# A change to a kernel

A Trainium2 kernel in raw Bass. Each change is traced through the code before it is run; then its result is given, and at the end why.

## The inputs

From the reference program:

~~~python
kernel_name = 'mk_gnn_resnorm_d4_gnn_r32_20a787'
~~~

The reference program's inputs, by name, type and shape:

~~~text
x: float32 [6250, 64]
src: int32 [100000]
dst: int32 [100000]
edge_attr_32: float32 [100000, 32]
edge_type_2: int32 [100000]
L0_gnn_relation_emb: float32 [2, 64]
L0_gnn_att_w: float32 [128, 1]
L0_gnn_att_b: float32 [1]
L0_gnn_W_w: float32 [64, 64]
L0_gnn_W_b: float32 [64]
L1_gnn_W_std: float32 [64, 64]
L1_gnn_a_src_std: float32 [64]
L1_gnn_a_dst_std: float32 [64]
L1_gnn_b_std: float32 [64]
L1_gnn_W_skip: float32 [128, 64]
L1_gnn_a_src_skip: float32 [64]
L1_gnn_a_dst_skip: float32 [64]
L1_gnn_b_skip: float32 [64]
L2_gnn_Wq: float32 [64, 64]
L2_gnn_bq: float32 [64]
L2_gnn_Wk: float32 [64, 64]
L2_gnn_bk: float32 [64]
L2_gnn_Wf: float32 [64, 64]
L2_gnn_bf: float32 [64]
L3_gnn_Wq: float32 [3, 64, 64]
L3_gnn_Wk: float32 [3, 64, 64]
L3_gnn_Wv: float32 [3, 64, 64]
L3_gnn_Wo: float32 [3, 64, 64]
L3_gnn_We: float32 [3, 32, 4]
L3_gnn_Wem: float32 [3, 160, 32]
L3_gnn_bem: float32 [3, 32]
L3_gnn_gn: float32 [3, 64]
L3_gnn_bn: float32 [3, 64]
L3_gnn_ge: float32 [3, 32]
L3_gnn_be: float32 [3, 32]
~~~

## The kernel

This version passes the check below. Parts that the changes do not touch are left out, as marked.

~~~python
from contextlib import ExitStack, contextmanager
import math
import numpy as np
import concourse.bass as bass
from concourse import mybir
F32 = mybir.dt.float32
I32 = mybir.dt.int32
BF16 = mybir.dt.bfloat16
ALU = mybir.AluOpType
ACT = mybir.ActivationFunctionType
AX = mybir.AxisListType
P = 128
N, E, D, DE, NH = 6250, 100000, 64, 32, 4
C = -(-N // P)
NP = P * C
K = 28
CHUNKS = 28
KT = K * CHUNKS
EP = P * KT
LOOPS = CHUNKS // 2
BIG = 1.0e30
REP = 4
ACC_ROWS = 2 * NP + P
E_ROWS = EP + 1 + P
B_ROWS = EP + NP
assert EP >= E and NP > N and KT % K == 0
class Link:
    def __init__(self, eng, sem, base=0):
        self.eng, self.sem, self.base, self.n = eng, sem, base, 0
    def __call__(self, ins):
        self.n += 1
        ins.then_inc(self.sem, 1)
        self.eng.wait_ge(self.sem, self.base + self.n)
def scratch(nc, name, shape, dtype=F32):
    return nc.sbuf_tensor(f"{name}_{nc.next_id()}", shape, dtype)
class Signals(dict):
    def __init__(self, nc, ctx, prefix, names, pairs):
        self.all = []
        for n in names.split():
            self[n] = ctx.enter_context(nc.semaphore(prefix + n))
            self.all.append(self[n])
        for n in pairs.split():
            self[n] = [ctx.enter_context(nc.semaphore(f"{prefix}{n}{i}")) for i in range(2)]
            self.all += self[n]
def words(shapes):
    return sum(math.prod(shape[1:]) for shape in shapes.values())
# ... lines 47 to 59 left out
def runs(numbers):
    out = []
    for n in sorted(numbers):
        if out and n == out[-1][1] + 1:
            out[-1][1] = n
        else:
            out.append([n, n])
    return out
class Phase:
    def __init__(self, nc, ctx):
        self.nc, self.ctx, self.opened, self.sems = nc, ctx, ExitStack(), []
    def signals(self, names, pairs="", prefix=""):
        made = Signals(self.nc, self.ctx, prefix, names, pairs)
        self.sems += made.all
        return made
    def sbuf(self, name, shape, dtype=F32):
        return self.ctx.enter_context(scratch(self.nc, name, shape, dtype))
    def shared(self, name, first, then):
        piece = self.sbuf(name, [P, max(words(first), words(then))])
        return views(piece, first), views(piece, then)
    def psum(self, name, shape):
        return self.ctx.enter_context(self.nc.psum_tensor(f"{name}_{self.nc.next_id()}", shape, F32))
    def block(self, drained=True):
        return self.opened.enter_context(self.nc.Block(no_gpsimd_drain=not drained))
@contextmanager
def phase(nc):
    with ExitStack() as ctx:
        s = Phase(nc, ctx)
        with s.opened:
            yield s
        with nc.Block(no_gpsimd_drain=True) as block:
            @block.gpsimd
            def _(gp):
                gp.dma_reset()
                for first, last in runs(h.num for h in s.sems):
                    gp.sem_clear(range(first, last + 1))
def node_rows(dram):
    return dram.rearrange("(c p) w -> p c w", p=P)
def table_rows(dram):
    return dram.rearrange("(p c) w -> p c w", p=P)
def edge_rows(dram):
    return dram[0:EP, :].rearrange("(p k) w -> p k w", p=P)
def edge_rows_after(dram, n):
    return dram[n:EP + n, :].rearrange("(p k) w -> p k w", p=P)
def offset(ap):
    return bass.IndirectOffsetOnAxis(ap=ap, axis=0)
def bc(ap, n):
    return ap.unsqueeze(len(ap.shape)).to_broadcast([*ap.shape, n])
def mid(ap, n):
    return ap.unsqueeze(1).to_broadcast([ap.shape[0], n, ap.shape[1]])
def flat(ap):
    return ap.rearrange("p a b -> p (a b)")
MASK_ROWS = 16
def mask_rows(bank):
    return bank[:, 0:MASK_ROWS * K].rearrange("p (f k) -> p f k", k=K)
def start_tiles():
    work = {n: [P, KT + 2] for n in ("dst_i", "dst_f", "lo_i", "lo_f", "hi_f", "src_i", "typ_i", "work", "kpos")}
    halves = dict(lo_hot=[P, 2, P, K // 2], hi_hot=[P, 2, C, K // 2], iota_w=[P, P, K // 2])
    later = dict(earlier=[P, K, P], sums=[P, 2, K, D])
    return (work, later), (halves, dict(pairs=[P, 2, K, P]))
def start(nc, g, a):
    with phase(nc) as ph:
        tables, hots = start_tiles()
        work, later = ph.shared("work", *tables)
        halves, pairs = ph.shared("hots", *hots)
        later.update(pairs)
        later["b_rows"] = ph.sbuf("b_rows", [P, 2, K, D])[:]
        banks = ph.psum("banks", [P, 8, 512])[:]
        ph.now = ph.block(drained=False)
        ready = prepare(nc, g, a, ph, banks, work, halves, later["b_rows"])
        layer0_edges(nc, g, a, ph, banks, later, ready)
def prepare(nc, g, a, ph, banks, tiles, halves, b_rows):
# ... lines 132 to 162 left out
    LOADS = 7
# ... lines 164 to 202 left out
    def _(gp):
        gp.iota(iota_i[:], [[1, P]], base=0, channel_multiplier=0).then_inc(s["pool_link"], 1)
        gp.iota(pcol_i[:], [[0, 1]], base=0, channel_multiplier=1).then_inc(s["pool_link"], 1)
        gp.iota(ncol_i[:], [[P, C]], base=0, channel_multiplier=1).then_inc(s["pool_link"], 1)
        gp.iota(row_i[:], [[1, C]], base=0, channel_multiplier=C).then_inc(s["pool_link"], 1)
        gp.iota(kpos, [[1, KT]], base=0, channel_multiplier=KT).then_inc(s["pool_link"], 1)
        gp.wait_ge(s["dst_loaded"], 16)
        for k in range(K):
            gp.indirect_dma_start(b_rows[:, 0, k, :], None, g.d_x[:, :],
                                  offset(dst_i[:, 1 + k:2 + k])).then_inc(s["first_rows"], 16)
        gp.wait_ge(s["first_rows"], 16 * K)
# ... lines 214 to 267 left out
        def table_row(out, ids, lo, lo_f, hi_f):
            link(nc.vector.tensor_scalar(lo, ids, P - 1, None, ALU.bitwise_and))
            link(nc.vector.tensor_tensor(hi_f, ids, lo, ALU.subtract))
            link(nc.vector.tensor_scalar(lo_f, lo, float(C), None, ALU.mult))
            link(nc.vector.scalar_tensor_tensor(out, hi_f, 1.0 / P, lo_f, ALU.mult, ALU.add))
# ... lines 273 to 337 left out
def layer0_edges(nc, g, a, ph, banks, tiles, ready):
    BANK = 8
    SG = [(k, min(k + BANK, K)) for k in range(0, K, BANK)]
    KG = [(k, k + 4) for k in range(0, K, 4)]
    SG_BANKS = len(SG)
    SPREAD = [(f, f + MASK_ROWS) for f in range(0, D, MASK_ROWS)]
# ... lines 344 to 346 left out
    b_rows, pairs, earlier, sums = (tiles[n] for n in "b_rows pairs earlier sums".split())
# ... lines 348 to 363 left out
    PER = K // REP
    LINKS = 6
    @block.sync
    def _(sp):
        sp.dma_start(relw[:], a["rel_rows"].partition_broadcast(P)).then_inc(s["loaded"], 16)
        sp.dma_start(att_b[:], a["att_b"].partition_broadcast(P)).then_inc(s["loaded"], 16)
        sp.wait_ge(s["x_spread"], 16 * C)
        with sp.Fori(0, LOOPS) as t:
            for b in range(2):
                cols = bass.ds((2 * t + b) * K, K)
                sp.wait_ge(s["b_turned"], 2 * t + b + 1)
                sp.dma_start(b_rows[:, 1 - b], edge_rows_after(g.d_b64, K)[:, cols, :]).then_inc(s["b_loaded"][1 - b], 16)
# ... lines 376 to 462 left out
        def turn_b(chunk, b, loads):
            nc.scalar.copy(mask_rows(ps_same[b])[:, :, 1:], mid(g.same[:, bass.ds(chunk * K + 1, K - 1)], MASK_ROWS))
            act.wait_ge(s["b_loaded"][b], 16 * loads)
            nc.scalar.copy(b_f[:, b], b_rows[:, b].rearrange("p k f -> p f k")).then_inc(s["b_turned"], 1)
# ... lines 467 to 502 left out
                        gp.wait_ge(added[b][r], 16 * (PER * t + k // REP + 1))
                    else:
                        gp.wait_ge(added[1 - b][r], 16 * (PER * (t + b) + 1))
                    gp.sem_inc(s["pool_steps"], 1)
                    gp.indirect_dma_start(g.d_acc[r][:, :], offset(idx[:, b, k:k + 1]), sums[:, b, k, :], None,
                                          compute_op=ALU.add).then_inc(added[b][r], 16)
        for r in range(REP):
            for b in range(2):
                gp.wait_ge(added[b][r], 16 * (PER * LOOPS + 1))
        gp.wait_ge(s["x_spread"], 16 * C)
NG = 7
GC = C // NG
GROUPS = [(j * GC, (j + 1) * GC) for j in range(NG)]
COLS = {"gat": 4}
PICKED = max(COLS.values())
AHEAD = 0
STEPS = AHEAD + CHUNKS
SETS = 7
SET = C // SETS
assert SETS * SET == C
def edge_tiles(kind, update=False, clear=None, **_):
    X = COLS.get(kind, 0)
    H = NH if kind == "multi" else 1
    R = D + 2 * H
    TW = {"gat": D + 2, "dot": 2 * D, "multi": 2 * D + DE if update else 2 * D}[kind]
    BW = {"gat": 1, "dot": D, "multi": D + DE if update else D}[kind]
    EW = DE if kind == "multi" else 1
    tiles = dict(b_rows=[P, K, BW], b_f=[P, 2, BW, K], values=[P, 2, R, K], state=[P, 2, K, R],
                 prod=[P, K, D if kind != "gat" else 1], e_rows=[P, 2, K, EW],
                 e_T=[P, K // 4 if kind == "multi" else 1, P], sq=[P, K, EW],
                 zeros=[P, K if clear is not None else 1, 96])
    if kind == "multi":
        tiles.update(em_rows=[P, 1, K, EW], em_out=[P, K, EW])
    if X:
        tiles.update(hot=[P, 2, X, SETS, P], keys=[P, 2, X, P], found=[P, X, SET, TW])
    return dict(rows=[P, 2, K, TW]), tiles
def widen_maxima(nc, out, maxima, width, heads):
    nc.vector.tensor_copy(out[:, 0:width].rearrange("p (h d) -> p h d", h=heads), bc(maxima, width // heads))
    return nc.vector.tensor_copy(out[:, width:width + heads], maxima)
def edges(nc, g, ph, banks, rows, tiles, ready, kind, a=None, update=False, clear=None):
    H = NH if kind == "multi" else 1
    FZ = D + H
    R = FZ + H
    table = {"gat": g.d_t66, "dot": g.d_t128, "multi": g.d_t160 if update else g.d_t128}[kind]
    TW = table.shape[1]
    v0 = TW - D if kind != "gat" else 0
    k0 = TW - 2 * D
    spread = {"gat": g.d_b1, "dot": g.d_b64, "multi": g.d_b96 if update else g.d_b64}[kind]
    BW = spread.shape[1]
    seed0 = D + 1 if kind == "gat" else 0
    states = g.d_e72 if kind == "multi" else g.d_e66
    multi = kind == "multi"
    EW = DE if multi else 1
    G4 = K // 4
    HALVES = ((0, 4), (4, G4))
    MR = min(BW, MASK_ROWS)
    PARTS = BW // MR
    PW = MR
    HF = D // H
    if multi:
        FR = HF // 2
        SCANS = [(h * HF + f, h * HF + f + FR, h * FR) for h in range(H) for f in range(0, HF, FR)]
    else:
        FR = FZ // 2 + 1
        SCANS = [(0, FR, 0), (FR, FZ, 0)]
    FA = SCANS[len(SCANS) // 2 - 1][1]
    LINES = [(k, k + K // 4) for k in range(0, K, K // 4)]
    X = COLS.get(kind, 0)
    KG = K - X
    s = ph.signals("pool_steps sp_steps we_read state_init dve_link logits_done exps_done loaded e_turned e_copied "
                   "we_product we_ready em_copied norm_filled pre_ready gelu_done centred squared var_ready rooted tail_saved "
                   "b_loaded b_turned spread_done mask_ready factors_wide states_done states_turned zeros_set "
                   "states_half tails_wide tails_turned join_link tails_shifted tails_exp tails_joined tails_given "
                   "hot_made cols_done cols_taken first_copied first_link",
                   "idx_ready e_loaded gathered rows_used stored e_ready e_stored keys_loaded em_loaded em_stored", "edge_")
    rows = rows["rows"]
    b_rows, b_f, values, state, prod, e_rows, e_T, sq, zeros = (
        tiles[n] for n in "b_rows b_f values state prod e_rows e_T sq zeros".split())
    idx = ph.sbuf("idx", [P, 2, K], I32)
    given = ph.sbuf("given", [P, FZ])
    maxima = ph.sbuf("maxima", [P, H, K + 1])
    logits = ph.sbuf("logits", [P, H, K])
    factors = ph.sbuf("factors", [P, 2, H, K])
    first_f = ph.sbuf("first_f", [P, H])
    stat = ph.sbuf("stat", [P, 2, K])
    w_cat = ph.sbuf("w_cat", [P, 16 + P])
    we_rows = ph.sbuf("we_rows", [P, K, NH])
    gs = ph.sbuf("gs", [P, 2, DE])
    prime = ph.sbuf("prime", [1, 5])
    wide = ph.sbuf("tail_maxima", [P, FZ])
    mx, sm = ph.sbuf("mx", [FZ, P + 1]), ph.sbuf("sm", [FZ, P + 1])
    fac = ph.sbuf("fac", [FZ, 2, P])
    if X:
        member = ph.sbuf("member", [P, X, SET])
        hot, keys, found = tiles["hot"], tiles["keys"], tiles["found"]
        first_rows = g.row.rearrange("p (s c) -> p s c", c=SET)[:, :, 0]
        ps_first = banks[:, 0, 0:SETS]
        ps_cols = [banks[:, 1 + i, 0:SET * TW] for i in range(X)]
    ps_eT, ps_em, ps_both, ps_same, ps_w, ps_keep = (
        banks[:, 0], banks[:, 1:3], banks[:, 1:4], banks[:, 5, 256:] if X else banks[:, 4], banks[:, 5], banks[:, 6:8])
    same_w = ps_same[:, 0:MR * K].rearrange("p (f k) -> p f k", k=K)
    weights = ps_w[:, 0:H * K].rearrange("p (h k) -> p h k", k=K)
    keep_z = ps_w[:, H * K:2 * H * K].rearrange("p (h k) -> p h k", k=K)
    keep = flat(ps_keep)[:, 0:(H * FR if multi else FR) * K].rearrange("p (f k) -> p f k", k=K)
    ps_t, ps_b = banks[:, 3, 0:2 * P], banks[:, 3, 2 * P:2 * P + 2 * FZ]
    THIRDS = [(i, q, min(q + 3, G4)) for i, q in enumerate(range(0, G4, 3))]
    def product(i, q0, q1):
        return ps_both[:, i, 0:(q1 - q0) * (16 + P)].rearrange("p (q x) -> p q x", x=16 + P)
    em_rows, em_out = (tiles[n] for n in ("em_rows", "em_out")) if multi else (None, None)
    norm = ps_em.rearrange("p a x -> p (a x)")[:, 0:K * DE].rearrange("p (k f) -> p k f", f=DE)
    def e_columns(b, q):
        return e_rows[:, b, 4 * q:4 * q + 4, :].rearrange("p k f -> p (k f)")
    block = ph.now
    def pairs(eng, body):
        with eng.Fori(0, LOOPS - 1 if X else LOOPS) as t:
            for b in range(2):
                body(t, b, True)
        if X:
            for b in range(2):
                body(LOOPS - 1, b, False)
    def step_keys(n):
        return g.d_key[bass.ds((n - 1) * X * P, X * P)].partition_broadcast(P)
    @block.sync
    def _(sp):
        if multi:
            sp.dma_start(w_cat[:], a["w_cat"]).then_inc(s["loaded"], 16)
            if not update:
                sp.dma_start(g.d_em[EP:EP + K, :], g.d_edge[0:K, :]).then_inc(s["em_stored"][1], 16)
            if update:
                sp.dma_start(em_rows[:, 0], edge_rows(g.d_em)[:, 0:K, :]).then_inc(s["em_loaded"][0], 16)
                sp.dma_start(gs[:], a["e_norm"].partition_broadcast(P)).then_inc(s["loaded"], 16)
        for n in range(1, AHEAD + 4 if X else 1):
            if n > 2:
                sp.wait_ge(s["hot_made"], X * (n - 2))
            sp.dma_start(keys[:, n % 2], step_keys(n)).then_inc(s["keys_loaded"][n % 2], 16)
        if clear is not None:
            sp.wait_ge(s["zeros_set"], 1)
        sp.wait_ge(ready["spread_done"], 16 * C)
        for c in range(2):
            if c:
                sp.wait_ge(s["b_turned"], c)
            sp.dma_start(b_rows[:], edge_rows(spread)[:, c * K:c * K + K, :]).then_inc(s["b_loaded"], 16)
        def one(t, b, more):
            chunk = 2 * t + b
            cols = bass.ds(chunk * K, K)
            if multi:
                if update:
                    sp.wait_ge(s["e_stored"][b], 16 * (t + 1))
                sp.sem_inc(s["sp_steps"], 1)
                sp.dma_start(e_rows[:, b], edge_rows(g.d_edge)[:, cols, :]).then_inc(s["e_loaded"][b], 16)
            sp.wait_ge(s["b_turned"], chunk + 2)
            sp.dma_start(b_rows[:], edge_rows_after(spread, 2 * K)[:, cols, :]).then_inc(s["b_loaded"], 16)
            if update:
                sp.sem_inc(s["sp_steps"], 1)
                sp.wait_ge(s["norm_filled"], chunk + 1)
                sp.dma_start(em_rows[:, 0], edge_rows_after(g.d_em, K)[:, cols, :]).then_inc(s["em_loaded"][0], 16)
            if X and more:
                sp.sem_inc(s["sp_steps"], 1)
                sp.wait_ge(s["hot_made"], X * (chunk + AHEAD + 2))
                sp.dma_start(keys[:, b], step_keys(chunk + AHEAD + 4)).then_inc(s["keys_loaded"][b], 16)
            if clear is not None:
                sp.dma_start(edge_rows(clear)[:, cols, :], zeros[:]).then_inc(s["e_stored"][b], 16)
            if kind == "dot":
                sp.dma_start(edge_rows(g.d_edge)[:, cols, :],
                             edge_rows(a["edge_pad"])[:, cols, :]).then_inc(s["e_stored"][b], 16)
        pairs(sp, one)
        if multi and not update:
            sp.wait_ge(s["em_stored"][1], 16)
        if update:
            sp.wait_ge(s["em_loaded"][0], 16 * (CHUNKS + 1))
        if kind == "dot" or clear is not None:
            for b in range(2):
                sp.wait_ge(s["e_stored"][b], 16 * LOOPS)
    @block.gpsimd
    def _(gp):
        def gather(t, b, columns):
            gp.wait_ge(s["rows_used"][b], t + 1)
            gp.wait_ge(s["idx_ready"][b], t + 1)
            gp.sem_inc(s["pool_steps"], 1)
            for k in range(columns):
                gp.indirect_dma_start(rows[:, b, k, :], None, table[:, :],
                                      offset(idx[:, b, k:k + 1])).then_inc(s["gathered"][b], 16)
        if X:
            gather(0, 0, KG - X * AHEAD)
            gather(0, 1, KG)
        with gp.Fori(1 if X else 0, LOOPS) as t:
            for b in range(2):
                gather(t, b, KG)
        gp.wait_ge(ready["spread_done"], 16 * C)
        gp.wait_ge(ready["seeded"], 16)
        gp.wait_ge(s["gathered"][0], 16 * (KG * LOOPS - X * AHEAD))
        gp.wait_ge(s["gathered"][1], 16 * KG * LOOPS)
    @block.scalar
    def _(act):
        def turn_e(n):
            for half, (q0, q1) in enumerate(HALVES):
                act.wait_ge(s["e_turned"], 2 * n + half + 1)
                nc.scalar.copy(flat(e_T[:, q0:q1, :]), ps_eT[:, 0:(q1 - q0) * P]).then_inc(s["e_copied"], 1)
        def widen_mask(start):
            nc.scalar.copy(same_w[:, :, 1:], mid(g.same[:, bass.ds(start + 1, K - 1)], MR)).then_inc(s["mask_ready"], 1)
        def save_product(chunk, cols):
            act.wait_ge(s["em_stored"][0], 16 * (chunk + 1))
            act.wait_ge(s["we_product"], chunk + 1)
            for i, q0, q1 in THIRDS:
                cp = nc.scalar.copy(we_rows[:, 4 * q0:4 * q1, :].rearrange("p (q k) h -> p q (k h)", k=4),
                                    product(i, q0, q1)[:, :, 0:16])
            cp.then_inc(s["we_ready"], 1)
            for i, q0, q1 in THIRDS:
                cp = nc.scalar.copy(em_out[:, 4 * q0:4 * q1, :].rearrange("p (q k) f -> p q k f", k=4),
                                    product(i, q0, q1)[:, :, 16:].rearrange("p q (k f) -> p q k f", k=4))
            cp.then_inc(s["em_copied"], 1)
            act.wait_ge(s["em_copied"], chunk + 2)
            act.dma_start(edge_rows(g.d_em)[:, cols, :], em_out[:]).then_inc(s["em_stored"][0], 16)
        def turn_b(chunk, b):
            act.wait_ge(s["b_loaded"], 16 * (chunk + 1))
            nc.scalar.copy(b_f[:, b], b_rows[:].rearrange("p k f -> p f k")).then_inc(s["b_turned"], 1)
        for b in range(2):
            act.dma_start(prime[0:1, b:b + 1], g.d_x[0:1, 0:1]).then_inc(s["stored"][b], 16)
            if update:
                act.dma_start(prime[0:1, 2 + b:3 + b], g.d_x[0:1, 0:1]).then_inc(s["e_stored"][b], 16)
        if multi:
            act.dma_start(prime[0:1, 4:5], g.d_x[0:1, 0:1]).then_inc(s["em_stored"][0], 16)
        act.wait_ge(s["state_init"], 1)
        widen_mask(0)
        for b in range(2):
            turn_b(b, b)
        if update:
            act.wait_ge(s["spread_done"], PARTS + 1)
            widen_mask(K)
        def one(t, b, more):
            chunk = 2 * t + b
            cols = bass.ds(chunk * K, K)
            if not update:
                act.wait_ge(s["spread_done"], (PARTS + 1) * (chunk + 1))
                widen_mask((chunk + 1) * K)
            if multi and not update:
                turn_e(chunk)
            if update:
                act.wait_ge(s["pre_ready"], chunk + 1)
                nc.scalar.activation(norm, norm, ACT.Gelu_apprx_tanh).then_inc(s["gelu_done"], 1)
                act.wait_ge(s["centred"], chunk + 1)
                nc.scalar.activation(sq[:], norm, ACT.Square).then_inc(s["squared"], 1)
                act.wait_ge(s["var_ready"], chunk + 1)
                nc.scalar.activation(stat[:, 1], stat[:, 1], ACT.Sqrt).then_inc(s["rooted"], 1)
                turn_e(chunk)
                act.wait_ge(s["e_ready"][b], t + 1)
                act.dma_start(edge_rows(g.d_edge)[:, cols, :], e_rows[:, b]).then_inc(s["e_stored"][b], 16)
            if update:
                act.wait_ge(s["spread_done"], (PARTS + 1) * (chunk + 2))
                widen_mask((chunk + 2) * K)
            if multi:
                save_product(chunk, cols)
            act.wait_ge(s["logits_done"], chunk + 1)
            nc.scalar.activation(weights, factors[:, 1], ACT.Exp)
            if multi:
                nc.scalar.activation(keep_z[:, :, 1:], factors[:, 0, :, 1:], ACT.Exp)
            nc.scalar.activation(first_f[:], factors[:, 0, :, 0], ACT.Exp).then_inc(s["exps_done"], 1)
            for h in range(H):
                wide = nc.scalar.activation(keep[:, h * FR:(h + 1) * FR, 1:], mid(factors[:, 0, h, 1:], FR), ACT.Exp)
            wide.then_inc(s["factors_wide"], 1)
            act.wait_ge(s["spread_done"], (PARTS + 1) * (chunk + 1) + 1)
            turn_b(chunk + 2, b)
            act.wait_ge(s["stored"][b], 16 * (t + 1))
            act.wait_ge(s["states_half"], chunk + 1)
            nc.scalar.copy(state[:, b, :, 0:FA], values[:, b, 0:FA, :].rearrange("p f k -> p k f"))
            act.wait_ge(s["states_done"], chunk + 1)
            nc.scalar.copy(state[:, b, :, FA:], values[:, b, FA:, :].rearrange("p f k -> p k f")).then_inc(s["states_turned"], 1)
            act.wait_ge(s["states_turned"], chunk + 3)
            act.dma_start(edge_rows(states)[:, cols, :], state[:, b]).then_inc(s["stored"][b], 16)
        pairs(act, one)
        act.wait_ge(s["tails_shifted"], 1)
        nc.scalar.activation(flat(fac[:]), flat(fac[:]), ACT.Exp).then_inc(s["tails_exp"], 1)
        for b in range(2):
            act.wait_ge(s["stored"][b], 16 * (LOOPS + 1))
            if update:
                act.wait_ge(s["e_stored"][b], 16 * (LOOPS + 1))
        if multi:
            act.wait_ge(s["em_stored"][0], 16 * (CHUNKS + 1))
    @block.tensor
    def _(pe):
        def columns(n, place, first=False):
            for i in range(X):
                if not first:
                    pe.wait_ge(s["cols_taken"], X * (n - 2) + i + 1)
                pe.wait_ge(s["hot_made"], X * (n - 1) + i + 1)
                for j in range(SETS):
                    mm = nc.tensor.matmul(ps_cols[i], hot[:, place, i, j, :],
                                          flat(g.proj[:, j * SET:(j + 1) * SET, :]),
                                          start=j == 0, stop=j == SETS - 1)
                mm.then_inc(s["cols_done"], 1)
        if X:
            pe.wait_ge(ready["result_copied"], ready["copied"])
            columns(1, 1, True)
            for n in range(2, AHEAD + 3):
                columns(n, n % 2)
            with pe.Fori(0, LOOPS - 1) as t:
                for b in range(2):
                    columns(2 * t + b + AHEAD + 3, 1 - b)
        def join_tails():
            pe.wait_ge(s["tails_wide"], 1)
            nc.tensor.transpose(ps_t[0:FZ, 0:P], g.tail[:, 0:FZ], g.ident[:])
            nc.tensor.transpose(ps_t[0:FZ, P:2 * P], wide[:], g.ident[:]).then_inc(s["tails_turned"], 1)
            pe.wait_ge(s["tails_joined"], 1)
            nc.tensor.transpose(ps_b[:, 0:FZ], sm[:, 0:P], g.ident[0:FZ, 0:FZ])
            nc.tensor.transpose(ps_b[:, FZ:2 * FZ], mx[:, 0:P], g.ident[0:FZ, 0:FZ]).then_inc(s["tails_given"], 1)
        if not multi:
            join_tails()
            return
        pe.wait_ge(s["loaded"], 16 * (2 if update else 1))
        def turn(n, b):
            for half, (q0, q1) in enumerate(HALVES):
                if half:
                    pe.wait_ge(s["e_copied"], 2 * n + 1)
                for q in range(q0, q1):
                    mm = nc.tensor.transpose(ps_eT[:, (q - q0) * P:(q - q0 + 1) * P],
                                             e_columns(b, q), g.ident[:])
                mm.then_inc(s["e_turned"], 1)
        def sums(chunk, b, round_):
            pe.wait_ge(s["em_copied"], chunk + 1)
            pe.wait_ge(s["spread_done"], (PARTS + 1) * (chunk + 1))
            for i, (q0, q1) in enumerate(HALVES):
                nc.tensor.matmul(ps_em[:, i, 0:(q1 - q0) * P], g.ident[:],
                                 b_f[:, b, D:D + DE, 4 * q0:4 * q1].rearrange("p f k -> p k f"), start=True, stop=False)
            pe.wait_ge(s["em_loaded"][0], 16 * (chunk + 1))
            for i, (q0, q1) in enumerate(HALVES):
                mm = nc.tensor.matmul(ps_em[:, i, 0:(q1 - q0) * P], g.ident[:], em_rows[:, 0, 4 * q0:4 * q1, :],
                                      start=False, stop=False)
            mm.then_inc(s["norm_filled"], 1)
            pe.wait_ge(s["gathered"][b], 16 * KG * (round_ + 1))
            for i, (q0, q1) in enumerate(HALVES):
                mm = nc.tensor.matmul(ps_em[:, i, 0:(q1 - q0) * P], g.ident[:], rows[:, b, 4 * q0:4 * q1, 0:DE],
                                      start=False, stop=True)
            mm.then_inc(s["pre_ready"], 1)
        with pe.Fori(0, LOOPS) as t:
            for b in range(2):
                chunk = 2 * t + b
                if update:
                    sums(chunk, b, t)
                    pe.wait_ge(s["e_ready"][b], t + 1)
                else:
                    pe.wait_ge(s["e_loaded"][b], 16 * (t + 1))
                turn(chunk, b)
                pe.wait_ge(s["em_copied"], chunk + 1)
                for i, q0, q1 in THIRDS:
                    for q in range(q0, q1):
                        if q % 4 == 0:
                            pe.wait_ge(s["e_copied"], 2 * chunk + q // 4 + 1)
                        mm = nc.tensor.matmul(ps_both[:, i, (q - q0) * (16 + P):(q - q0 + 1) * (16 + P)], e_T[:, q, :], w_cat[:],
                                              start=True, stop=True)
                mm.then_inc(s["we_product"], 1)
        join_tails()
    LINKS = {"gat": 6, "dot": 7, "multi": 12 if update else 6}[kind] + (2 if X else 0)
    @block.vector
    def _(v):
        def one_hots(place, loads):
            v.wait_ge(s["keys_loaded"][place], 16 * loads)
            for i in range(X):
                nc.vector.tensor_tensor(hot[:, place, i], mid(keys[:, place, i, :], SETS), bc(ps_first, P),
                                        ALU.is_equal).then_inc(s["hot_made"], 1)
        def pick(n, out, link):
            link(nc.vector.tensor_tensor(member[:], mid(g.iota[:, 0:SET], X), bc(g.in_set[:, n - 1, :], SET), ALU.is_equal))
            for i in range(X):
                v.wait_ge(s["cols_done"], X * (n - 1) + i + 1)
                nc.vector.tensor_tensor(found[:, i], ps_cols[i].rearrange("p (c w) -> p c w", w=TW),
                                        bc(member[:, i], TW), ALU.mult).then_inc(s["cols_taken"], 1)
            v.wait_ge(s["cols_taken"], X * n)
            link(nc.vector.tensor_reduce(out, found.rearrange("p x c w -> p x w c"), AX.X, ALU.add))
        for b in range(2):
            nc.vector.tensor_copy(idx[:, b], g.src[:, b * K:b * K + K]).then_inc(s["idx_ready"][b], 1)
        for b in range(2):
            v.sem_inc(s["rows_used"][b], 1)
        if X:
            nc.vector.tensor_copy(ps_first, first_rows).then_inc(s["first_copied"], 1)
            v.wait_ge(s["first_copied"], 1)
            v.wait_ge(ready["result_copied"], ready["copied"])
            one_hots(1, 1)
            one_hots(0, 1)
            link = Link(v, s["first_link"])
            for n in range(AHEAD):
                pick(n + 1, rows[:, 0, KG - X * (AHEAD - n):K - X * (AHEAD - n), :], link)
                one_hots((n + 3) % 2, (n + 4) // 2)
        v.wait_ge(ready["spread_done"], 16 * C)
        v.wait_ge(ready["seeded"], 16)
        if clear is not None:
            nc.vector.memset(zeros[:], 0.0).then_inc(s["zeros_set"], 1)
        nc.vector.memset(maxima[:], -BIG)
        nc.vector.memset(values[:, 1], 0.0)
        nc.vector.memset(keep[:, :, 0:1], 0.0)
        if multi:
            nc.vector.memset(keep_z[:, :, 0:1], 0.0)
        nc.vector.memset(same_w[:, :, 0:1], 0.0).then_inc(s["state_init"], 1)
        for b in range(2):
            v.sem_inc(s["states_turned"], 1)
        v.sem_inc(s["we_read"], 1)
        v.sem_inc(s["em_copied"], 1)
        v.wait_ge(s["state_init"], 1)
        if update:
            v.wait_ge(s["loaded"], 32)
        def spread_part(chunk, b, start, i, before):
            if i == 0:
                v.wait_ge(s["b_turned"], chunk + 1)
                first = b_f[:, b, :, 0]
                nc.vector.scalar_tensor_tensor(first, before, g.same[:, bass.ds(start, 1)], first,
                                               ALU.mult, ALU.add).then_inc(s["spread_done"], 1)
                v.wait_ge(s["spread_done"], (PARTS + 1) * chunk + 1)
                v.wait_ge(s["mask_ready"], chunk + 1)
            part = flat(b_f[:, b, i * PW:(i + 1) * PW, :])
            mask = ps_same[:, 0:PW * K]
            nc.vector.tensor_tensor_scan(part, mask, part, 0.0, ALU.mult, ALU.add).then_inc(s["spread_done"], 1)
        for i in range(PARTS):
            spread_part(0, 0, 0, i, g.seed[:, seed0:seed0 + BW])
        if X:
            pick(AHEAD + 1, rows[:, 0, KG:K, :], link)
            one_hots((AHEAD + 3) % 2, (AHEAD + 4) // 2)
        def one(t, b, more):
            chunk = 2 * t + b
            link = Link(v, s["dve_link"], chunk * LINKS)
            G, B, V = rows[:, b], b_f[:, b].rearrange("p f k -> p k f"), values[:, b]
            cut_c = g.cut[:, bass.ds(chunk * K, K)]
            def spread_next(i):
                spread_part(chunk + 1, 1 - b, (chunk + 1) * K, i, b_f[:, b, :, K - 1])
            v.wait_ge(s["spread_done"], (PARTS + 1) * (chunk + 1))
            v.wait_ge(s["gathered"][b], 16 * (KG * (t + 1) - (X * AHEAD if b == 0 else 0)))
            nc.vector.tensor_copy(idx[:, b], g.src[:, bass.ds((chunk + 2) * K, K)]).then_inc(s["idx_ready"][b], 1)
            if update:
                e = e_rows[:, b]
                spread_next(0)
                spread_next(1)
                v.wait_ge(s["gelu_done"], chunk + 1)
                v.wait_ge(s["e_loaded"][b], 16 * (t + 1))
                link(nc.vector.tensor_tensor(norm, norm, e, ALU.add))
                link(nc.vector.tensor_reduce(stat[:, 0], norm, AX.X, ALU.add))
                nc.vector.scalar_tensor_tensor(norm, bc(stat[:, 0], DE), -1.0 / DE, norm,
                                               ALU.mult, ALU.add).then_inc(s["centred"], 1)
                spread_next(2)
                v.wait_ge(s["squared"], chunk + 1)
                link(nc.vector.tensor_reduce(stat[:, 1], sq[:], AX.X, ALU.add))
                nc.vector.tensor_scalar(stat[:, 1], stat[:, 1], 1.0 / DE, 1e-5, ALU.mult, ALU.add).then_inc(s["var_ready"], 1)
                v.wait_ge(s["centred"], chunk + 1)
                link(nc.vector.tensor_tensor(norm, norm, mid(gs[:, 0], K), ALU.mult))
                v.wait_ge(s["rooted"], chunk + 1)
                link(nc.vector.reciprocal(stat[:, 1], stat[:, 1]))
                link(nc.vector.tensor_tensor(norm, norm, bc(stat[:, 1], DE), ALU.mult))
                nc.vector.tensor_tensor(e, norm, mid(gs[:, 1], K), ALU.add).then_inc(s["e_ready"][b], 1)
            if kind == "gat":
                link(nc.vector.tensor_tensor(logits[:, 0], G[:, :, D], B[:, :, 0], ALU.add))
                spread_next(0)
                link(nc.vector.scalar_tensor_tensor(logits[:, 0], logits[:, 0], 0.2, logits[:, 0], ALU.mult, ALU.max))
            else:
                for i, (q0, q1) in enumerate(LINES):
                    last = nc.vector.tensor_tensor(prod[:, q0:q1], G[:, q0:q1, k0:k0 + D], B[:, q0:q1, 0:D], ALU.mult)
                    if update and i < 3:
                        spread_next(PARTS - 3 + i)
                link(last)
                link(nc.vector.tensor_reduce(logits[:].rearrange("p h k -> p k h"),
                                             prod[:].rearrange("p k (h d) -> p k h d", h=H), AX.X, ALU.add))
                if kind == "dot":
                    link(nc.vector.scalar_tensor_tensor(logits[:, 0], logits[:, 0], 0.2, logits[:, 0],
                                                        ALU.mult, ALU.max))
            if multi:
                v.wait_ge(s["we_ready"], chunk + 1)
                nc.vector.scalar_tensor_tensor(logits[:], logits[:], 0.25, we_rows[:].rearrange("p k h -> p h k"),
                                               ALU.mult, ALU.add).then_inc(s["we_read"], 1)
                v.wait_ge(s["we_read"], chunk + 2)
            for h in range(H):
                last = nc.vector.tensor_tensor_scan(maxima[:, h, 1:], cut_c, logits[:, h], maxima[:, h, 0:1],
                                                    ALU.add, ALU.max)
            link(last)
            nc.vector.tensor_tensor(factors[:, 1], logits[:], maxima[:, :, 1:], ALU.subtract)
            link(nc.vector.tensor_tensor(factors[:, 0], maxima[:, :, 0:K], mid(cut_c, H), ALU.add))
            nc.vector.tensor_tensor(factors[:, 0], factors[:, 0], maxima[:, :, 1:], ALU.subtract).then_inc(s["logits_done"], 1)
            if kind != "gat" and not update:
                for i in range(PARTS):
                    spread_next(i)
            v.wait_ge(s["logits_done"], chunk + 1)
            v.wait_ge(s["states_turned"], chunk + 1)
            nc.vector.tensor_copy(V[:, FZ:R, :], maxima[:, :, 1:])
            nc.vector.tensor_copy(maxima[:, :, 0:1], maxima[:, :, K:K + 1])
            v.wait_ge(s["exps_done"], chunk + 1)
            nc.vector.tensor_copy(V[:, D:FZ, :], weights)
            nc.vector.tensor_tensor(V[:, 0:D, :].rearrange("p (h d) k -> p h d k", h=H),
                                    G[:, :, v0:v0 + D].rearrange("p k (h d) -> p h d k", h=H),
                                    weights.unsqueeze(2).to_broadcast([P, H, HF, K]),
                                    ALU.mult).then_inc(s["rows_used"][b], 1)
            before = values[:, 1 - b, 0:FZ, K - 1]
            nc.vector.tensor_tensor(given[:, 0:D].rearrange("p (h d) -> p h d", h=H),
                                    before[:, 0:D].rearrange("p (h d) -> p h d", h=H),
                                    bc(first_f[:], HF), ALU.mult)
            link(nc.vector.tensor_tensor(given[:, D:FZ], before[:, D:FZ], first_f[:], ALU.mult))
            v.wait_ge(s["rows_used"][b], t + 2)
            link(nc.vector.tensor_tensor(V[:, 0:FZ, 0], V[:, 0:FZ, 0], given[:], ALU.add))
            v.wait_ge(s["factors_wide"], chunk + 1)
            if multi:
                nc.vector.tensor_tensor_scan(flat(V[:, D:FZ, :]), flat(keep_z), flat(V[:, D:FZ, :]), 0.0,
                                             ALU.mult, ALU.add)
            for f0, f1, m in SCANS:
                last = nc.vector.tensor_tensor_scan(flat(V[:, f0:f1, :]), flat(keep[:, m:m + f1 - f0, :]),
                                                    flat(V[:, f0:f1, :]), 0.0, ALU.mult, ALU.add)
                if f1 == FA:
                    last.then_inc(s["states_half"], 1)
            last.then_inc(s["states_done"], 1)
            v.wait_ge(s["states_done"], chunk + 1)
            if X and (more or b == 0):
                pick(chunk + AHEAD + 2, rows[:, 1 - b, KG:K, :], link)
            if X and more:
                one_hots(b, t + 2 + AHEAD // 2 + b)
            assert link.n == LINKS or not more, (kind, update, link.n)
        pairs(v, one)
        nc.vector.memset(mx[:, 0:1], -BIG)
        nc.vector.memset(sm[:, 0:1], 0.0)
        nc.vector.tensor_copy(g.tail[:, 0:R], values[:, 1, :, K - 1])
        widen_maxima(nc, wide, values[:, 1, FZ:R, K - 1], D, H).then_inc(s["tails_wide"], 1)
        link = Link(v, s["join_link"])
        v.wait_ge(s["tails_wide"], 1)
        v.wait_ge(s["tails_turned"], 1)
        link(nc.vector.tensor_tensor_scan(mx[:, 1:], g.pass_cut[0:FZ, :], ps_t[0:FZ, P:2 * P], mx[:, 0:1],
                                          ALU.add, ALU.max))
        nc.vector.tensor_tensor(fac[:, 1], ps_t[0:FZ, P:2 * P], mx[:, 1:], ALU.subtract)
        link(nc.vector.tensor_tensor(fac[:, 0], mx[:, 0:P], g.pass_cut[0:FZ, :], ALU.add))
        nc.vector.tensor_tensor(fac[:, 0], fac[:, 0], mx[:, 1:], ALU.subtract).then_inc(s["tails_shifted"], 1)
        v.wait_ge(s["tails_exp"], 1)
        link(nc.vector.tensor_tensor(fac[:, 1], fac[:, 1], ps_t[0:FZ, 0:P], ALU.mult))
        nc.vector.tensor_tensor_scan(sm[:, 1:], fac[:, 0], fac[:, 1], sm[:, 0:1], ALU.mult, ALU.add).then_inc(s["tails_joined"], 1)
        v.wait_ge(s["tails_given"], 1)
        link(nc.vector.tensor_copy(g.given[:, 0:2 * FZ], ps_b))
PART_BUFS = 4
TURNS = ((0, 4), (4, GC))
assert C == NG * GC and GC <= 8
def node_tiles(kind, width=D, extra=False, w_o=None, out_w=0, out=None, **_):
    R = D + 2 * (NH if kind == "multi" else 1)
    summing = kind == "sum"
    tiles = dict(agg=[P, C, D], part=[P, PART_BUFS if summing else 1, 2, REP, GC * D if summing else 1],
                 st=[P, C, 1 if summing else R], own=[P, GC, D], tmp=[P, GC, D])
    if out is None and out_w:
        tiles["out"] = [P, C, out_w]
    turned = dict(agg_T=[D + 1 if summing else D, 2 if w_o is not None else 1, GC, P],
                  rows_T=[width + (1 if extra else 0), 2, GC, P])
    return turned, tiles
def nodes(nc, g, ph, banks, turned, tiles, kind, rows=None, bias=None, gelu=False, renew=False, w_o=None, h_norm=None, copy=None,
          store=None,
          width=D, weights=None, from_sbuf=False, extra=False, out_w=0, out=None, tables=(),
          spread=None, seed=None):
    H = NH if kind == "multi" else 1
    FZ = D + H
    R = FZ + H
    states = g.d_e72 if kind == "multi" else g.d_e66
    gat, multi, summing = kind == "gat", kind == "multi", kind == "sum"
    norm = renew or not gat
    norms = 2 if store is not None else 1
    mix = multi or summing
    mix_in = D + 1 if summing else D
    PARTS, BUFS = 2 * REP, PART_BUFS
# ... lines 1055 to 1065 left out
    NB = len(pieces)
# ... lines 1067 to 1078 left out
    both = ph.sbuf("both", [P, FZ])
# ... lines 1080 to 1101 left out
        def load_sums(j):
            for ty in range(2):
                for r in range(REP):
                    sums = table_rows(g.d_acc[r][ty * NP:(ty + 1) * NP, :])[:, slice(*groups[j]), :]
                    sp.dma_start(part[:, j % BUFS, ty, r, :].rearrange("p (c f) -> p c f", f=D),
                                 sums).then_inc(s[f"collected{j}"], 16)
# ... lines 1108 to 1128 left out
        def join():
            v.wait_ge(s["boundary"], 16)
            link(widen_maxima(nc, wide, edge_state[:, FZ:R], D, H))
            given = g.given[:, 0:2 * FZ].rearrange("p (a f) -> p a f", a=2)
            link(nc.vector.tensor_tensor(both[:], wide[:], given[:, 1], ALU.max))
            nc.vector.tensor_tensor(fac2[:, 0], wide[:], both[:], ALU.subtract)
            nc.vector.tensor_tensor(fac2[:, 1], given[:, 1], both[:], ALU.subtract).then_inc(s["scanned"], 1)
            v.wait_ge(s["tails_exp"], 1)
            nc.vector.tensor_tensor(fac2[:, 0], fac2[:, 0], edge_state[:, 0:FZ], ALU.mult)
            link(nc.vector.tensor_tensor(fac2[:, 1], fac2[:, 1], given[:, 0], ALU.mult))
            nc.vector.tensor_tensor(merged[:, 0:FZ], fac2[:, 0], fac2[:, 1], ALU.add)
            nc.vector.tensor_copy(merged[:, FZ:R], both[:, D:FZ]).then_inc(s["scanned"], 1)
# ... lines 1141 to 1229 left out
    def turned_rows(step, j):
        return (agg, agg_T, D) if step == "mix" else (rows, rows_T, width)
# ... lines 1232 to 1236 left out
        def functions(j):
            cols = slice(*groups[j])
            if gat:
                act.wait_ge(s["shifted"], j + 1)
                nc.scalar.activation(flat(share[:]), flat(share[:]), ACT.Exp).then_inc(s["exp_done"], 1)
            if gelu:
                act.wait_ge(s["summed"], j + 1)
                nc.scalar.activation(fresh[:, cols, :], fresh[:, cols, :], ACT.Gelu).then_inc(s["gelu_done"], 1)
            for n in range(norms if norm else 0):
                act.wait_ge(s["var_ready"], norms * j + n + 1)
                nc.scalar.activation(stat[:, 1], stat[:, 1], ACT.Sqrt).then_inc(s["rooted"], 1)
        def copy_turned(step, j):
            _, turned_T, w = turned_rows(step, j)
            if j >= 2:
                act.wait_ge(s["mixed" if step == "mix" else "multiplied"], j - 1 if step == "mix" else NB * (j - 1))
            for i, (k0, k1) in enumerate(TURNS):
                act.wait_ge(s["turned"], 2 * place[step, j] + i + 1)
                nc.scalar.copy(flat(turned_T[0:w, j % 2, k0:k1, :]),
                               ps_turn[i][0:w, 0:(k1 - k0) * P]).then_inc(s["turn_copied"], 1)
        def before_projection(j):
            if summing:
                act.wait_ge(s["mixed"], j + 1)
                nc.scalar.activation(agg[:, slice(*groups[j]), :].rearrange("p c f -> p (c f)"),
                                     ps_mix[:, 0:GC * D], ACT.Tanh).then_inc(s["activated"], 1)
            if mix and j + 1 < NG:
                copy_turned("mix", j + 1)
            functions(j)
# ... lines 1264 to 1337 left out
def layer(nc, g, node, edge=None):
    with phase(nc) as ph:
        turned, rows = ph.shared("turned", *[f for f, _ in (node_tiles(**node), edge_tiles(**edge) if edge else ({}, {}))])
        wide, chunk = ph.shared("wide", *[f for _, f in (node_tiles(**node), edge_tiles(**edge) if edge else ({}, {}))])
        banks = ph.psum("banks", [P, 8, 512])[:]
        ph.now = ph.block()
        ready = nodes(nc, g, ph, banks, turned, wide, **node)
        if edge:
            edges(nc, g, ph, banks, rows, chunk, ready, **edge)
class Graph:
    pass
def build(nc, a, out):
    g = Graph()
    with ExitStack() as ctx:
        def sb(name, shape, dt=F32):
            return ctx.enter_context(nc.sbuf_tensor(name, shape, dt))
        def dram(name, shape, dt=F32):
            return nc.dram_tensor(name, shape, dt, kind="Internal").ap()
        g.x, g.h = sb("x", [P, C, D]), sb("h", [P, C, D])
        g.ident, g.ones, g.iota = sb("ident", [P, P]), sb("ones", [P, P]), sb("iota", [P, P])
        g.before, g.after = sb("before", [P, P]), sb("after", [P, P])
# ... lines 1359 to 1381 left out
        def w_edges(i):
            return {k: a[k][i] for k in ("w_cat", "e_norm")}
# ... lines 1384 to 1406 left out
_OUT = ((N, D), "float32")
def lay_out(x, src, dst, edge_attr_32, edge_type_2, L0_gnn_relation_emb, L0_gnn_att_w, L0_gnn_att_b, L0_gnn_W_w,
# ... lines 1409 to 1412 left out
    def padded(v, shape, fill=0):
        out = np.full(shape, fill, v.dtype)
        out[tuple(slice(0, n) for n in v.shape)] = v
        return out
# ... lines 1417 to 1420 left out
    L = L3_gnn_Wq.shape[0]
# ... lines 1422 to 1456 left out
def kernel(**inputs):
    import concourse.bacc as bacc
    from concourse.bass_utils import run_bass_kernel_spmd
    laid = {k: np.ascontiguousarray(v) for k, v in lay_out(**{k: np.asarray(v) for k, v in inputs.items()}).items()}
    nc = bacc.Bacc("TRN2", target_bir_lowering=False, num_devices=1,
                   dynamic_dma_scratch_size=32768)
    aps = {k: nc.dram_tensor(f"in_{k}", v.shape, mybir.dt.from_np(v.dtype), kind="ExternalInput").ap()
           for k, v in laid.items()}
    out = nc.dram_tensor("out_0", (NP, D), F32, kind="ExternalOutput").ap()
    build(nc, aps, out)
    r = run_bass_kernel_spmd(nc, [{f"in_{k}": v for k, v in laid.items()}], core_ids=[0])
    return np.ascontiguousarray(r.results[0]["out_0"][0:N])
~~~

## The check

Each version is built for the chip and then run in the instruction-level simulator with its race detector on. The run must end, and the outputs must be finite and agree with the reference within bounds. A version can fail by a data race, a semaphore race, a deadlock, NaN or inf, wrong values, a read of memory that it has not written, or a refusal by the build. The simulator fills memory that was never written with NaN and refuses most reads of bytes that still belong to an earlier tile.

## Change 1, to the kernel above

~~~diff
--- before.py
+++ after.py
@@ -700,13 +700,14 @@
                 nc.scalar.copy(flat(e_T[:, q0:q1, :]), ps_eT[:, 0:(q1 - q0) * P]).then_inc(s["e_copied"], 1)
         def widen_mask(start):
             nc.scalar.copy(same_w[:, :, 1:], mid(g.same[:, bass.ds(start + 1, K - 1)], MR)).then_inc(s["mask_ready"], 1)
-        def save_product(chunk, cols):
-            act.wait_ge(s["em_stored"][0], 16 * (chunk + 1))
+        def save_logits(chunk):
             act.wait_ge(s["we_product"], chunk + 1)
             for i, q0, q1 in THIRDS:
                 cp = nc.scalar.copy(we_rows[:, 4 * q0:4 * q1, :].rearrange("p (q k) h -> p q (k h)", k=4),
                                     product(i, q0, q1)[:, :, 0:16])
             cp.then_inc(s["we_ready"], 1)
+        def save_next(chunk, cols):
+            act.wait_ge(s["em_stored"][0], 16 * (chunk + 1))
             for i, q0, q1 in THIRDS:
                 cp = nc.scalar.copy(em_out[:, 4 * q0:4 * q1, :].rearrange("p (q k) f -> p q k f", k=4),
                                     product(i, q0, q1)[:, :, 16:].rearrange("p q (k f) -> p q k f", k=4))
@@ -751,7 +752,7 @@
                 act.wait_ge(s["spread_done"], (PARTS + 1) * (chunk + 2))
                 widen_mask((chunk + 2) * K)
             if multi:
-                save_product(chunk, cols)
+                save_logits(chunk)
             act.wait_ge(s["logits_done"], chunk + 1)
             nc.scalar.activation(weights, factors[:, 1], ACT.Exp)
             if multi:
@@ -760,6 +761,8 @@
             for h in range(H):
                 wide = nc.scalar.activation(keep[:, h * FR:(h + 1) * FR, 1:], mid(factors[:, 0, h, 1:], FR), ACT.Exp)
             wide.then_inc(s["factors_wide"], 1)
+            if multi:
+                save_next(chunk, cols)
             act.wait_ge(s["spread_done"], (PARTS + 1) * (chunk + 1) + 1)
             turn_b(chunk + 2, b)
             act.wait_ge(s["stored"][b], 16 * (t + 1))
@@ -850,6 +853,7 @@
                         mm = nc.tensor.matmul(ps_both[:, i, (q - q0) * (16 + P):(q - q0 + 1) * (16 + P)], e_T[:, q, :], w_cat[:],
                                               start=True, stop=True)
                 mm.then_inc(s["we_product"], 1)
+        pe.wait_ge(s["em_copied"], CHUNKS + 1)
         join_tails()
     LINKS = {"gat": 6, "dot": 7, "multi": 12 if update else 6}[kind] + (2 if X else 0)
     @block.vector
~~~

### Trace

1. The hunks.
   - Hunk 1 splits `save_product`. `save_logits` keeps the `we_product` wait, the `we_rows` copies and `we_ready`. `save_next` holds the `em_stored[0]` wait, the `em_out` copies from `ps_both` (banks 1 to 3), `em_copied` and the store into `g.d_em`.
   - Hunk 2 calls `save_logits` at the old place.
   - Hunk 3 calls `save_next` after `factors_wide`, before `turn_b`.
   - Hunk 4 adds PE `wait_ge(s["em_copied"], CHUNKS + 1)` before `join_tails()`, multi only.

2. `save_logits`, chunk 0: ACT waits `we_product` >= 1, and PE increments it on its last product matmul. Can ACT overwrite `we_rows` before Vector has read the old ones? At chunk 1, ACT has already passed `logits_done` >= 1. Vector reaches that increment only after `v.wait_ge(s["we_read"], chunk + 2)`. The read has therefore completed.

3. The product stays in PSUM longer. What can overwrite banks 1 to 3 before `save_next`?
   - G4 = 7 gives THIRDS (0,0,3), (1,3,6), (2,6,7), at most 432 words per bank.
   - PE writes them in `sums` (update) and in the product loop, both behind `em_copied` >= chunk + 1.
   - Vector's starting `sem_inc` makes it 1; `save_next(0)` makes it 2. PE at chunk 1 needs 2, at chunk 14 needs 15, at chunk 27 needs 28, so each waits for the previous chunk's last `em_out` copy.
   - ScalarE's queue is strict FIFO, so the `we_rows` copies precede that copy.
   - Next-chunk `turn` can run ahead, but it writes only bank 0.

4. Does Vector touch banks 1 to 3 while ACT now reads them? After `we_ready`, Vector uses bank 4 (`ps_same`), bank 5 (`weights`, `keep_z`) and banks 6 and 7 (`keep`). Its next use of `norm` waits `gelu_done` of the next chunk. That gelu follows `save_next` on ACT and needs `pre_ready`, hence PE's `em_copied` wait. No bank is shared at once.

5. `e_T`: `turn_e(chunk+1)` overwrites it on ACT. The product matmuls that read it are finished once `we_product` is seen, and that wait remains in `save_logits`. It closes there.

6. `em_out` and its store. The prime DMA gives `em_stored[0]` = 16. `save_next(0)` waits 16, copies, waits `em_copied` >= 2, and stores to reach 32. Chunk 1 waits 32; chunk 27 waits 448. The end waits 16*29 = 464, which is 1 + 28 completions. Only one `em_out` store is in flight at each wait, since the next is issued after it.

7. DRAM `d_em` in update: SP's load at chunk 27 reads the next partition's chunk-0 rows, stored by ACT at chunk 0. Is that still ordered?
   - SP waits `norm_filled` >= 28; PE's `sums(27)` waited `em_copied` >= 28, from `save_next(26)`.
   - That call first waited `em_stored[0]` >= 432, so the stores through chunk 25 have landed.
   - Loads at other chunks take rows after the current chunk, and a store to chunk c follows PE's `em_loaded` wait for c through `we_product`.

8. Could the new position close a cycle?
   - At chunk c, `save_next` needs an older store and a product already seen. Its own waits need nothing from Vector but the starting increment.
   - Vector, meanwhile, waits `exps_done` and `factors_wide`, both incremented before it.
   - Vector in update also runs spreads for c+1 needing `b_turned` c+2, made by `turn_b(c+1)` in ACT's iteration c-1 (the first two before the loop). Mask `widen_mask` keeps its place.
   - PE at c+1 blocks on `em_copied` c+2, which ACT supplies. SP's `norm_filled` and `em_loaded` chain then continues. No cycle appears.

9. `turn_b(chunk+2, b)` overwrites `b_f[:, b]`. PE's read in `sums(chunk)` was finished at `pre_ready`. Vector's product reads precede `logits_done`, and its carry read is covered by the `spread_done` wait ending in `+ 1`. The relocation only delays this write.

10. The last chunk. `ps_t` and `ps_b` lie in bank 3, and the third piece of the last product is in bank 3 too. Previously `factors_wide` came after the copies, so `tails_wide` implied them. Now Vector may reach `tails_wide` while ACT still copies. The added PE wait asks for 29, and the total is 1 + 28 = 29. It is exact and reachable, and it holds the transposes until the final copy. Vector reads `ps_t` only after `tails_turned`. The gat and dot kinds return earlier and have no such copies.

11. Semaphore ordering: ACT cannot raise `em_copied` before Vector's starting increment. ACT's first raise needs `we_product`, and PE's product needs `em_copied` >= 1. The new wait at 29 needs every increment. The names `chunk` and `cols` are passed in, and operand forms are unchanged. No tile grows.

12. Weighing: no fault found. The riskiest new access is ACT's late read of bank 3 for chunk 27 against the tail transposes. It is closed by `pe.wait_ge(s["em_copied"], CHUNKS + 1)`. In-loop overwrites are closed by `pe.wait_ge(s["em_copied"], chunk + 1)`. The forecast is that the version passes.

Verdict before the run: it passes the check (chance of passing: 93 in 100).

### Result

The version passed the check.

## Why change 1 passed

A near version failed with a data race:

~~~text
PsumBankConflict: PSUM bank conflict (core 0): PE WRITE(banks_8943) and the earlier Activation READ(banks_8943) both use PSUM bank 3, partitions 0-31, and nothing orders them: the earlier instruction is Activation instruction #2456 and engine PE is only synchronized with Activation instructions through #2453.
Prior Instruction I-10151 : ACT TensorCopy out=[dt.float32@wide_8942_set+20576:[[20704, 128], [1, 128]]] in=[dt.float32@banks_8943_set+1552:[[4096, 128], [1, 128]]]  update:S[edge_em_copied]++1
[cut]
~~~

From that version to this one:

~~~diff
--- before.py
+++ after.py
@@ -854,4 +854,5 @@
                                               start=True, stop=True)
                 mm.then_inc(s["we_product"], 1)
+        pe.wait_ge(s["em_copied"], CHUNKS + 1)
         join_tails()
     LINKS = {"gat": 6, "dot": 7, "multi": 12 if update else 6}[kind] + (2 if X else 0)
~~~

The edit moves ScalarE's three `em_out` copies behind `factors_wide`. The third, `product(2, 6, 7)`, reads bank 3, where `ps_t` and `ps_b` also lie. Before the edit, ScalarE made those copies before `factors_wide`; Vector waited for that before the last scans and `tails_wide`, and PE waited for `tails_wide`, so that chain covered the copies. After the move the chain ends before them.

`pe.wait_ge(s["em_copied"], CHUNKS + 1)` restores the order. Vector's starting increment plus 28 from `save_next` make exactly 29, so the wait needs the last one. Inside the loop, `pe.wait_ge(s["em_copied"], chunk + 1)` guards the banks against the next chunk's writes.

The near version lacks only that added wait. Its message names a PE write to bank 3 against a ScalarE read at `banks_8943_set+1552`. Bank 3 starts at word 3 * 512 = 1536, and 16 more is where the `[:, :, 16:]` slice begins. The read carries `edge_em_copied`. PE was synchronized only through #2453, and three copies end at #2456; that #2453 is the last `keep` activation, and that the PE write is the first tail transpose, is likely.

The deciding rule, in the message and the Trainium skill's PSUM page, is that two engines must be ordered per bank and 32-partition quadrant. The pass says nothing about a chip run (not run).

The trace in hindsight. The forecast was right. Step 10 decided it: it found that `factors_wide` no longer covers the copies, placed the third piece and the tail tiles in bank 3, and counted 1 + 28 = 29. The near version's message confirms that exposure. Step 3's in-loop counts (2 at chunk 1, 15 at chunk 14, 28 at chunk 27) recount correctly, as do 448 and 464 in step 6 and 432 in step 7. The pass settles the doubts in steps 7 and 8, about `g.d_em` rows and a cycle, for the simulator. No step rested on left-out lines.

To carry over. When a PSUM read is moved past the increment that later work relied on, check after the loop too: another engine's first write to that bank and 32-partition quadrant must be ordered after the last read, here by a wait on that reader's own increment.
